# A change to a kernel

A Trainium2 kernel in raw Bass. Each change is traced through the code before it is run; then its result is given, and at the end why.

## The inputs

From the reference program:

~~~python
kernel_name = 'mk_seq_preln_d1_jaxref_r4_24ad5a'
_drawn_inputs = setup_inputs
def setup_inputs(seed: int=0):
    np.random.seed(seed)
    _w = jnp.asarray
    def _L0_attn_setup():
        import jax, jax.numpy as jnp
        import numpy as np
        import math
        DIM = 256
        NUM_HEADS = 16
        HEAD_DIM = DIM // NUM_HEADS
        MAX_BIAS = 8.0
        SCALE = HEAD_DIM ** (-0.5)
        def _alibi_slopes(n):
            def pow2(n):
                start = 2.0 ** (-2.0 ** (-(math.log2(n) - 3)))
                return [start * start ** i for i in range(n)]
            if math.log2(n).is_integer():
                return pow2(n)
            c = 2 ** math.floor(math.log2(n))
            return pow2(c) + _alibi_slopes(2 * c)[0::2][:n - c]
        def _rotate_half(t):
            t1, t2 = jnp.split(t, 2, axis=-1)
            return jnp.concatenate([-t2, t1], axis=-1)
        key = jax.random.key(seed)
        k1, k2, k3, k4 = jax.random.split(key, 4)
        B, N, C = (2, 512, DIM)
        x = jax.random.normal(k1, (B, N, C), dtype=jnp.float32)
        qkv_w = jax.random.normal(k2, (3 * C, C), dtype=jnp.float32) * C ** (-0.5)
        proj_w = jax.random.normal(k3, (C, C), dtype=jnp.float32) * C ** (-0.5)
        proj_b = jax.random.normal(k4, (C,), dtype=jnp.float32) * 0.01
        slopes = jnp.asarray(np.array(_alibi_slopes(NUM_HEADS), dtype=np.float32))
        return {'x': x, 'qkv_w': qkv_w, 'proj_w': proj_w, 'proj_b': proj_b, 'slopes': slopes}
    _L0_attn_in = _L0_attn_setup()
    def _L0_ffn_setup():
        import jax, jax.numpy as jnp
        import numpy as np
        key = jax.random.key(seed)
        k1, k2, k3, k4, k5 = jax.random.split(key, 5)
        d_in, d_out, r = (256, 256, 32)
        x = jax.random.normal(k1, (8, 2048, d_in), dtype=jnp.float32)
        W = jax.random.normal(k2, (d_out, d_in), dtype=jnp.float32) * (1.0 / np.sqrt(d_in))
        b = jax.random.normal(k3, (d_out,), dtype=jnp.float32) * 0.01
        V_r = jax.random.normal(k4, (d_in, r), dtype=jnp.float32) * (1.0 / np.sqrt(d_in))
        C = jax.random.normal(k5, (d_out, r), dtype=jnp.float32) * (1.0 / np.sqrt(r))
        return {'x': x, 'W': W, 'b': b, 'V_r': V_r, 'C': C}
    _L0_ffn_in = _L0_ffn_setup()
    _d = {'L0_attn_x': _L0_attn_in['x'], 'L0_attn_qkv_w': _L0_attn_in['qkv_w'], 'L0_attn_proj_w': _L0_attn_in['proj_w'], 'L0_attn_proj_b': _L0_attn_in['proj_b'], 'L0_attn_slopes': _L0_attn_in['slopes'], 'L0_ffn_W': _L0_ffn_in['W'], 'L0_ffn_b': _L0_ffn_in['b'], 'L0_ffn_V_r': _L0_ffn_in['V_r'], 'L0_ffn_C': _L0_ffn_in['C']}
    _x0 = _d['L0_attn_x']
    _d['L0_attn_x'] = jax.random.normal(jax.random.fold_in(jax.random.key(seed), 1), (32, 512, 256), dtype=_x0.dtype)
    del _x0
    return _d
def setup_inputs(seed=0):
    import zlib
    import numpy as np
    out = dict(_drawn_inputs(seed))
    spreads = {}
    factors = {'L0_attn_proj_b': 6.307, 'L0_ffn_b': 8.0}
    for name, (base, spread) in spreads.items():
        noise = np.random.default_rng([zlib.crc32(name.encode()), seed]).standard_normal(out[name].shape)
        drawn = base * np.exp(spread * noise) if base else spread * noise
        out[name] = jnp.asarray(drawn.astype(out[name].dtype))
    for name, factor in factors.items():
        out[name] = (out[name] * factor).astype(out[name].dtype)
    return out
~~~

## The kernel

This version passes the check below. Parts that the changes do not touch are left out, as marked.

~~~python
from contextlib import ExitStack
import numpy as np
import concourse.bass as bass
from concourse import mybir
F32 = mybir.dt.float32
F32R = mybir.dt.float32r
ALU = mybir.AluOpType
ACT = mybir.ActivationFunctionType
P = 128
NB, N, C = 32, 512, 256
H, D = 16, 16
T = N // P
KC = C // P
HG = 4
G = H // HG
NH = NB * H
R_LORA = 32
MAX_BIAS = 8.0
ROOT_C = float(C) ** 0.5
SCALE = float(D) ** -0.5
EPS = 1e-5
LOWEST = -3.0e38
PARTS = 3
BIAS_ROWS = 4 * (T - 1)
HALF = P // 2
QUARTERS, QUARTER = 4, 32
STEP = PARTS + 1
BIAS_ROW = PARTS
M_ROW = BIAS_ROW + STEP * BIAS_ROWS
M_ROWS = D - BIAS_ROWS
PAIRS = 4
FREE = (T - 1) * P
U_W = FREE + H * N
T_LAG, PV_LAG = 11, 12
QK = ((-24, (2, 1, 1)), (-21, (1, 1, 1, 1)), (-10, (2, 2)), (-4, (2, 1, 1)))
V = ((-8, (2, 2)), (-6, (2, 2)))
PROJ = ((66, (2, 2)), (68, (2, 2)))
FFN = ((82, (2, 2)), (84, (2, 2)))
XT, DEN, X2T = (-26, -25), (63, 64), (79, 80)
ROTATE = (-11, -9, -4, -1)
FIRST_SLOT = -21
SOONER = 6
END_SLOT = (NB - 1) * H + 45
def shape_constants():
    f = np.float32
    inv_freq = (f(1.0) / np.power(f(10000.0), np.arange(0, D, 2, dtype=f) / f(D))).astype(f)
    freqs = (np.arange(N, dtype=f)[:, None] * inv_freq[None, :]).astype(f)
    sin, cos = np.sin(freqs.astype(np.float64)).astype(f), np.cos(freqs.astype(np.float64)).astype(f)
    def rows(first, second):
        a = np.stack([first.T, second.T], 0)
        return np.broadcast_to(a[None, :, :, None, :], (2, 2, D // 2, PAIRS, N)).reshape(P, N).astype(f)
    q = np.arange(P, dtype=f)[:, None]
    before = np.minimum(np.arange(P, dtype=f)[None, :] - q, 0).astype(f)
# ... lines 54 to 66 left out
    def spread(a):
        return np.broadcast_to(a[None, :, None, :], (2, D, PAIRS, a.shape[-1])).reshape(P, -1)
# ... lines 69 to 82 left out
def layer(nc, x, qkv_w, proj_w, proj_b, slopes, w, wb, v_r, c_r, consts, out):
    ctx = ExitStack()
    with ctx:
        def sb(name, shape, dt=F32):
            return ctx.enter_context(nc.sbuf_tensor(name, shape, dt))
        def ps(name, shape, dt=F32):
            return ctx.enter_context(nc.psum_tensor(name, shape, dt))
        def sem(name):
            return ctx.enter_context(nc.semaphore(name))
# ... lines 92 to 123 left out
        at = sb("at", [P, 2, 2, PAIRS, 2, N], F32R)
# ... lines 125 to 127 left out
        max_t = sb("max_t", [2 * 8, N], F32R)
# ... lines 129 to 134 left out
        x_res = sb("x_res", [P, T, C])
        x1 = sb("x1", [P, T, C])
# ... lines 137 to 140 left out
        ps_misc = ps("ps_misc", [P, 512])
# ... lines 142 to 177 left out
        max_split = sem("max_split")
        max_turned = sem("max_turned")
        max_placed = sem("max_placed")
        t_done = sem("t_done")
        diag_done = sem("diag_done")
        exp_done = sem("exp_done")
        pv_done = sem("pv_done")
        o_copied = sem("o_copied")
        num_placed = sem("num_placed")
        den_placed = sem("den_placed")
        den_done = sem("den_done")
        attn_done = sem("attn_done")
        res_loaded = sem("res_loaded")
        res_biased = sem("res_biased")
        x1_done = sem("x1_done")
        x1_biased = sem("x1_biased")
        x2t_done = sem("x2t_done")
        y_done = sem("y_done")
        stored = sem("stored")
        misc_full = sem("misc_full")
        wld = pt[:, 0, :, :].rearrange("p a b -> p (a b)")
        wq_nat = wld[:, 0:6 * C].rearrange("p (a c) -> p a c", a=6)
        wld2 = pt[:, 1, :, :].rearrange("p a b -> p (a b)")
        proj_nat = wld2[:, 0:512].rearrange("p (a c) -> p a c", a=2)
        proj_turn = x_hat2[:, 0:4, :].rearrange("p a b -> p (a b)")[:, 0:512] \
            .rearrange("p (a k c) -> p a k c", a=2, k=KC)
        w_nat = wld2[:, 512:1024].rearrange("p (a c) -> p a c", a=2)
        vr_nat = wld2[:, 1024:1088].rearrange("p (a c) -> p a c", a=2)
        cr_nat = wld2[:, 1088:1152].rearrange("p (a c) -> p a c", a=2)
        before = wld2[:, 1152:1152 + P]
        q_rows = o_sb[0:2 * D, :, :].rearrange("p a b -> p (a b)")
        q_placed = x_res[0:2 * D, 2:4, :].rearrange("p a b -> p (a b)").bitcast(F32R)
        k_rows = x1[:, 0:2, :].rearrange("p a b -> p (a b)")
        k_whole = [x1[:, 2:4, :].rearrange("p a b -> p (a b)"), k_rows]
        k_high = [num[:, f, :] for f in range(2)]
        k_placed = [attn_t[:, f, :].bitcast(F32R) for f in range(2)]
# ... lines 214 to 237 left out
        full_at, fillings = {}, [0]
        emptied_by = {"s0": (max_done, T * NH), "s1": (max_done, T * NH)}
        def bank_of(kind, b, u):
            if b < NB - 1 or u == 0:
                return "misc"
            return {"den": "s0", "proj": "s1", "x2t": "s0", "ffn": "s1"}.get(kind, "misc")
        def bank_at(kind, b, u):
            bank = bank_of(kind, b, u)
            return ps_misc[:, :] if bank == "misc" else ps_s[:, int(bank[1]), :]
        def batch_at(slot, begin):
            b, off = divmod(slot - begin, H)
            return b if off == 0 and 0 <= b < NB else None
        def sooner_at(slot, begin):
            if slot == H + begin - SOONER:
                return 1
            b = batch_at(slot, begin)
            return None if b == 1 else b
        def group_at(slot, begin):
            gg, off = divmod(slot - begin, HG)
            return gg if off == 0 and 0 <= gg < NB * G else None
        def half_at(slot, begin):
            hb, off = divmod(slot - begin, 8)
            return hb if off == 0 and 0 <= hb < 2 * NB else None
        def due(half, begin, counts=(1,)):
            for i, count in enumerate(counts):
                b, off = divmod(half - begin - i, 2 * H)
                if off == 0 and 0 <= b < NB:
                    return b, range(sum(counts[:i]), sum(counts[:i]) + count)
            return None, ()
        def complete_at(half, begin, counts=(1,)):
            b, off = divmod(half - begin - len(counts) + 1, 2 * H)
            return b if off == 0 and 0 <= b < NB else None
        def chunk_complete(half):
            for c, piece in enumerate(QK):
                b = complete_at(half, *piece)
                if b is not None:
                    return 4 * b + c
            return None
        def chunk_rotated(slot):
            for c, begin in enumerate(ROTATE):
                b = batch_at(slot, begin)
                if b is not None:
                    return 4 * b + c
            return None
        def scores_bank(n, t):
            return ps_t[:, t, :] if n < T_LAG else ps_s[:, t % 2, :]
        def head_at(slot, begin):
            return slot - begin if 0 <= slot - begin < NH else None
        def operand(n, s):
            b, h = divmod(n, H)
            f, i, r = h // 8, h % 8 // 2, h % 2
            return at[r * HALF:(r + 1) * HALF, b % 2, f, i, s, :]
        def chunk_of(cc):
            b, c = divmod(cc, 4)
            return b, c // 2, c % 2
        def tensor_program():
            pe = nc.tensor
            def misc_bank(kind, b=0, u=0):
                bank = bank_of(kind, b, u)
                if bank in emptied_by:
                    emptied, count = emptied_by[bank]
                    pe.wait_ge(emptied, count)
                return bank_at(kind, b, u)
            def misc_filled(matmul, name, emptied, count):
                matmul.then_inc(misc_full, 1)
                fillings[0] += 1
                full_at[name] = fillings[0]
                emptied_by[bank_of(*name) if len(name) == 3 else "misc"] = (emptied, count)
            def turn_tokens(kind, b, kc, src, ready, ready_count, done):
                bank = misc_bank(kind, b, kc)
                if (kind, b, kc) == ("xt", 0, 0):
                    pe.wait_ge(first_xhat, 1)
                else:
                    pe.wait_ge(ready, ready_count)
                for t in range(T):
                    ins = pe.transpose(bank[:, t * P:(t + 1) * P], src[:, t, kc * P:(kc + 1) * P], ident[:, :])
                misc_filled(ins, (kind, b, kc), done, KC * b + kc + 1)
            def project_qk(cc, quarter, bank):
                b, f, s = chunk_of(cc)
                part, kc = divmod(quarter, KC)
                if quarter == 0 and cc % 4 == 0:
                    pe.wait_ge(xt_done, KC * (b + 1))
                columns = slice(part * C, (part + 1) * C)
                for q in range(QUARTERS):
                    col = s * C + f * P + q * QUARTER
                    ins = pe.matmul(bank[q * QUARTER:(q + 1) * QUARTER, columns], wqkv_t[:, kc, col:col + QUARTER],
                                    xt[:, kc, columns], start=(kc == 0), stop=(kc == KC - 1), skip_group_check=True)
                if quarter == 3:
                    misc_filled(ins, ("qk", cc), raw_done, cc + 1)
            def linear(quarter, bank, kind, b, u, src, weight, ready, ready_count, done):
                if u == 0 and quarter == 0:
                    pe.wait_ge(ready, ready_count)
                part, kc = divmod(quarter, KC)
                t = 2 * u + part
                for q in range(QUARTERS):
                    tok = t * P + q * QUARTER
                    ins = pe.matmul(bank[q * QUARTER:(q + 1) * QUARTER, part * C:(part + 1) * C],
                                    src[:, kc, tok:tok + QUARTER], weight[:, kc, :],
                                    start=(kc == 0), stop=(kc == KC - 1), skip_group_check=True)
                if quarter == 3:
                    misc_filled(ins, (kind, b, u), done, 2 * b + u + 1)
            def max_scores(n, t):
                k = T * n + t
                if t == 0 and n == 0:
                    pe.wait_ge(rows_placed, 16 * 3)
                if t == 0 and n == 8:
                    pe.wait_ge(rows_placed, 16 * 5)
                if t == 0 and n % H == 0 and n >= 2 * H:
                    pe.wait_ge(max_cleared, 32 * (n // H - 1))
                if t == 0 and n % 8 == 0:
                    pe.wait_ge(stacked, 16 * PARTS * (n // 8 + 1))
                if n < T_LAG:
                    if k >= T:
                        pe.wait_ge(max_done, k - T + 1)
                elif n > T_LAG or t >= 2:
                    pe.wait_ge(max_done, k - 1)
                pe.matmul(scores_bank(n, t), operand(n, 0)[:, t * P:(t + 1) * P], operand(n, 1),
                          start=True, stop=True).then_inc(s_done, 1)
            def exp_scores(n, j):
                if n % 8 == 0 and j == 0:
                    pe.wait_ge(max_placed, 32 * (n // 8 + 1))
                if n == 0:
                    pe.wait_ge(max_done, T * (T_LAG - 1) + j + 1)
                elif j % 2 == 0:
                    pe.wait_ge(exp_done, 2 * n + j // 2 - 1)
                pe.matmul(ps_t[:, j, :], operand(n, 1)[:, j * P:(j + 1) * P], operand(n, 0),
                          start=True, stop=True).then_inc(t_done, 1)
            def weighted_values(n, j):
# ... lines 366 to 377 left out
                if j == T - 1:
                    ins.then_inc(pv_done, 1)
            def max_rows(hb):
                bank = misc_bank("max")
                pe.wait_ge(max_split, hb + 1)
                for t in range(T):
                    ins = pe.transpose(bank[0:2 * 8, t * P:(t + 1) * P], max2[:, t, :], ident[:, :])
                misc_filled(ins, ("max", hb), max_turned, hb + 1)
            def spread_denominators(b, kc):
                bank = misc_bank("den", b, kc)
                if kc == 0:
                    pe.wait_ge(den_done, 2 * b + 2)
                for t in range(T):
                    for q in range(QUARTERS):
                        ins = pe.matmul(bank[q * QUARTER:(q + 1) * QUARTER, t * P:(t + 1) * P],
                                        spread_den[:, kc, t, q * QUARTER:(q + 1) * QUARTER], den[:, :],
                                        start=True, stop=True, skip_group_check=True)
                misc_filled(ins, ("den", b, kc), attn_done, KC * b + kc + 1)
            def turn_weights():
                pe.wait_ge(weights_loaded, 16 * len(weights))
                for kc in range(KC):
                    for a in range(6):
                        ins = pe.transpose(flat_t[:, (kc * 6 + a) * P:(kc * 6 + a + 1) * P],
                                           wq_nat[:, a, kc * P:(kc + 1) * P], ident[:, :])
                ins.then_inc(qkv_turned, 1)
            def turn_factors(kc):
                for a in range(2):
                    dst = flat_o[0:R_LORA, kc * C + a * P:kc * C + (a + 1) * P]
                    ins = pe.transpose(dst, (vr_nat, cr_nat)[kc][:, a, :], ident[:, :])
                if kc == 1:
                    ins.then_inc(prepared, 1)
            def finish_weights():
                pe.wait_ge(proj_ordered, 1)
                for kc in range(KC):
                    for a in range(2):
                        ins = pe.transpose(ps_s[:, kc, a * P:(a + 1) * P], proj_turn[:, a, kc, :], ident[:, :])
                ins.then_inc(weights_turned, 1)
                pe.wait_ge(prepared, 2)
                for kc in range(KC):
                    for a in range(2):
                        dst = flat_o[:, kc * C + a * P:kc * C + (a + 1) * P]
                        pe.matmul(dst, vc_t[:, kc * P:(kc + 1) * P], vc_t[:, C + a * P:C + (a + 1) * P],
                                  start=True, stop=False)
                        ins = pe.matmul(dst, w_nat[:, a, kc * P:(kc + 1) * P], ident[:, :], start=False, stop=True)
                ins.then_inc(prepared, 1)
            def keep_busy(count):
                for _ in range(count):
                    pe.matmul(ps_t[:, 0, :], ident[:, :], wqkv_t[:, 0, 0:N], start=True, stop=True)
            turn_weights()
            for slot in range(FIRST_SLOT, END_SLOT):
                n, nt, nv = head_at(slot, 0), head_at(slot, T_LAG), head_at(slot, PV_LAG)
                hb = half_at(slot, 8)
                if slot == -12:
                    pe.wait_ge(qkv_scaled, 1)
                if slot == -8:
                    finish_weights()
                if slot == -4:
                    pe.wait_ge(prepared, 5)
                    pe.wait_ge(act_weights, 1)
                if slot == (NB - 1) * H + 28:
                    keep_busy(4)
                if slot == (NB - 1) * H + 35:
                    keep_busy(7)
                if slot == (NB - 1) * H + 41:
                    keep_busy(1)
                for half in range(2):
                    now = 2 * slot + half
                    for t in (2 * half, 2 * half + 1):
                        if n is not None:
# ... lines 447 to 449 left out
                    for u in range(2):
                        b, quarters = due(now, *V[u])
                        for quarter in quarters:
                            if quarter == 0:
# ... lines 454 to 489 left out
        def vector_program():
            dve = nc.vector
            def scale_qkv_weight():
                dve.wait_ge(qkv_turned, 1)
                for kc in range(KC):
                    for chunk in range(4):
                        col = kc * 3 * C + chunk * P
                        src = flat_t[:, col:col + P].rearrange("p (i x d) -> p x d i", i=PAIRS, d=D // 2)
                        dst = wqkv_t[:, kc, chunk * P:(chunk + 1) * P].rearrange("p (x d i) -> p x d i", i=PAIRS, d=D // 2)
                        dve.tensor_scalar(dst, src, SCALE if chunk < 2 else 1.0, None, ALU.mult)
                for kc in range(KC):
                    ins = dve.tensor_copy(wqkv_t[:, kc, 2 * C:3 * C], flat_t[:, (3 * kc + 2) * C:(3 * kc + 3) * C])
                ins.then_inc(qkv_scaled, 1)
            def slope_parts():
                steps = [0]
                def then(instruction):
                    steps[0] += 1
                    instruction.then_inc(slope_step, 1)
                    dve.wait_ge(slope_step, steps[0])
                def rows_of(f):
                    then(dve.tensor_scalar(k_whole[f], k_rows, slope_of_row[:, f:f + 1], None, ALU.mult))
                    then(dve.tensor_copy(k_high[f].bitcast(F32R), k_whole[f]))
                    then(dve.tensor_tensor(k_whole[f], k_whole[f], k_high[f], ALU.subtract))
                    then(dve.tensor_scalar(k_high[f], k_high[f], pick[:, 0:1], None, ALU.mult))
                    dve.scalar_tensor_tensor(out=k_placed[f], in0=k_whole[f], scalar=pick[:, 1:2], in1=k_high[f],
                                             op0=ALU.mult, op1=ALU.add).then_inc(rows_done, 1)
                then(dve.tensor_scalar(slope8[:, :], slope8[:, :], MAX_BIAS, None, ALU.mult))
                for f in range(2):
# ... lines 518 to 525 left out
            def normalise_last():
                dve.wait_ge(rstd_done2, NB)
                dve.nop(nofuse=True)
                for t in range(2):
                    ins = dve.tensor_scalar(x_hat2[:, t, :], x1[:, t, :], minus_mean[:, 1, t:t + 1],
                                            rstd[:, 1, t:t + 1], ALU.add, ALU.mult)
                ins.then_inc(xhat_done2, 1)
            def row_maximum(n, t):
                hb, hh = divmod(n, 8)
# ... lines 535 to 541 left out
                off = FREE + h * N - t * P
                unused = early_junk[:, t, :] if n < T_LAG else junk[:, t % 2, :]
                dve.tensor_tensor_reduce(unused, scores_bank(n, t), alibi[:, off:off + N], 1.0, LOWEST,
                                         ALU.add, ALU.max, row_max[:, hb % 2, t, hh:hh + 1]).then_inc(max_done, 1)
            def diagonal_bias(n, pair):
                h = n % H
                dve.wait_ge(t_done, T * n + 2 * pair + 2)
                whole = ps_t[:, :, :]
                blocks = bass.AP(whole.tensor, whole.offset + 2 * pair * (N + P), [[T * N, P], [N + P, 2], [1, P]])
                table = diag[:, :].rearrange("p (o q) -> p o q", o=1).broadcast_to([P, 2, P])
                dve.scalar_tensor_tensor(out=blocks, in0=table, scalar=slope8[:, h:h + 1], in1=blocks,
                                         op0=ALU.mult, op1=ALU.add).then_inc(diag_done, 1)
            def denominators(b, half):
                if half == 0:
                    dve.wait_ge(den_placed, 16 * G * (b + 1))
                mine = slice(half * HALF, (half + 1) * HALF)
                dve.reciprocal(den[0:T * H, mine], den[0:T * H, mine]).then_inc(den_done, 1)
            def divide(b, kc):
                dve.wait_ge(misc_full, full_at["den", b, kc])
                if kc == 0:
                    dve.wait_ge(num_placed, 16 * T * G * (b + 1))
                    if b:
                        dve.wait_ge(x1_done, 2 * b)
                dve.tensor_tensor(attn_t[:, kc, :], bank_at("den", b, kc), num[:, kc, :], ALU.mult).then_inc(attn_done, 1)
            def add_linear(kind, b, u, dst, other, other_ready, done):
                dve.wait_ge(misc_full, full_at[kind, b, u])
                if u == 0:
                    dve.wait_ge(other_ready, b + 1)
                bank = bank_at(kind, b, u)
                two = slice(2 * u, 2 * u + 2)
                dve.tensor_tensor(dst[:, two, :], bank.rearrange("p (t c) -> p t c", t=2),
                                  other[:, two, :], ALU.add).then_inc(done, 1)
            dve.memset(spread_den[T * H:P, :, :, :], 0.0)
            dve.memset(den[T * H:P, :], 0.0)
            dve.memset(alibi[:, 0:U_W // 2], 0.0).then_inc(cleared, 1)
            dve.wait_ge(rows_loaded, 16 * len(rows))
            slope_parts()
            dve.wait_ge(weights_loaded, 16 * len(weights))
            for a in range(2):
                for kc in range(KC):
                    for g in range(2):
                        col = kc * P + g * HALF
                        src = proj_nat[:, a, col:col + HALF].rearrange("p (i d) -> p d i", i=HG)
                        dst = proj_turn[:, a, kc, g * HALF:(g + 1) * HALF].rearrange("p (d i) -> p d i", i=HG)
                        ins = dve.tensor_copy(dst, src)
            ins.then_inc(proj_ordered, 1)
            dve.wait_ge(prepared, 1)
            dve.tensor_copy(vc_t, flat_o[0:R_LORA, :]).then_inc(prepared, 1)
# ... lines 590 to 602 left out
            for s in range(2):
                dve.tensor_tensor(halves[:, s, 0, :], rope_a[:, s, :], swapped[:, s, :], ALU.add).then_inc(high_done, 1)
            for s in range(2):
                dve.tensor_tensor(rope_a[:, s, :], rope_a[:, s, :], swapped[:, s, :], ALU.add).then_inc(qk_done, 1)
            for s in range(2):
                dve.wait_ge(qk_done, s + 1)
                dve.tensor_tensor(halves[:, s, 1, :], rope_a[:, s, :], halves[:, s, 0, :].bitcast(F32),
                                  ALU.subtract).then_inc(low_done, 1)
            for slot in range(FIRST_SLOT, END_SLOT):
                n, nt = head_at(slot, 0), head_at(slot, T_LAG)
                for half in range(2):
                    if n is not None:
                        row_maximum(n, 2 * half)
                        row_maximum(n, 2 * half + 1)
                    for part in range(2):
                        b = batch_at(slot, (29, 30)[part])
                        if b is not None and half == 1 - part:
                            denominators(b, part)
                    now = 2 * slot + half
                    for kc in range(KC):
                        b = complete_at(now, DEN[kc])
                        if b is not None:
                            divide(b, kc)
                    for u in range(2):
                        b = complete_at(now, *PROJ[u])
                        if b is not None:
                            add_linear("proj", b, u, x1, x_res, res_biased, x1_done)
                        b = complete_at(now, *FFN[u])
                        if b is not None:
                            add_linear("ffn", b, u, y, y, x1_biased, y_done)
                    if nt is not None:
                        diagonal_bias(nt, half)
                if slot == (NB - 1) * H + 37:
                    normalise_last()
        def scalar_program():
            act = nc.scalar
            def copy_turned(kind, b, kc, dst, done):
                act.wait_ge(misc_full, full_at[kind, b, kc])
                act.activation(dst[:, kc, :], bank_at(kind, b, kc), ACT.Copy, scale=ROOT_C).then_inc(done, 1)
            def take_mean(b, t):
                if t == 0:
                    act.wait_ge(x_loaded, 16 * (b + 1))
                    if b >= 4:
                        act.wait_ge(stored, 16 * (b - 3))
                act.activation(x_hat[:, t, :], x_in[:, t, :], ACT.Copy, scale=-1.0 / C,
                               accum_out=minus_mean[:, 0, t:t + 1]).then_inc(mean_done, 1)
            def take_squares(b, t):
                act.wait_ge(mean_done, T * b + t + 1)
                act.activation(x_hat[:, t, :], x_in[:, t, :], ACT.Square, bias=minus_mean[:, 0, t:t + 1],
                               accum_out=squares[:, 0, t:t + 1]).then_inc(squares_done, 1)
            def take_mean2(b, t):
                if t % 2 == 0:
                    act.wait_ge(x1_done, 2 * b + t // 2 + 1)
                act.activation(x_hat2[:, t, :], x1[:, t, :], ACT.Copy, scale=-1.0 / C,
                               accum_out=minus_mean[:, 1, t:t + 1]).then_inc(mean_done2, 1)
            def take_squares2(b, t):
                act.wait_ge(mean_done2, T * b + t + 1)
                act.activation(x_hat2[:, t, :], x1[:, t, :], ACT.Square, bias=minus_mean[:, 1, t:t + 1],
                               accum_out=squares[:, 1, t:t + 1]).then_inc(squares_done2, 1)
            def place_v(b, u):
                act.wait_ge(misc_full, full_at["v", b, u])
                if b >= 2:
                    act.wait_ge(pv_done, H * (b - 1))
                dst = v_one[:, b % 2, 2 * u:2 * u + 2, :, :].rearrange("p t h e -> p (t h) e")[:, :, 0:D]
                act.copy(dst, ps_misc[:, :].rearrange("p (x d) -> p x d", d=D)).then_inc(v_staged, 1)
            def place_max(hb, r):
                b, f = divmod(hb, 2)
                row = r * HALF + M_ROW
                dst = at[row:row + STEP + 1:STEP, b % 2, f, :, 0, :]
                act.wait_ge(max_turned, hb + 1)
                act.dma_start(dst.bitcast(F32), max_t[8 * r:8 * r + 8, :].bitcast(F32)).then_inc(max_placed, 16)
            def empty_bank(now):
                slot, half = divmod(now, 2)
                hb = half_at(slot, 8)
                if hb is not None and half == 1:
                    act.wait_ge(misc_full, full_at["max", hb])
                    if hb:
                        act.wait_ge(max_placed, 32 * hb)
                    act.copy(max_t[:, :], ps_misc[0:2 * 8, :]).then_inc(max_turned, 1)
                cc = chunk_complete(now)
                if cc is not None:
                    act.wait_ge(misc_full, full_at["qk", cc])
                    if cc:
                        act.wait_ge(rope_done, cc)
                    act.copy(raw[:, :], ps_misc[:, :]).then_inc(raw_done, 1)
                for u in range(2):
                    b = complete_at(now, *V[u])
                    if b is not None:
                        place_v(b, u)
                for kc in range(KC):
                    b = complete_at(now, XT[kc])
                    if b is not None:
                        copy_turned("xt", b, kc, xt, xt_done)
                    b = complete_at(now, X2T[kc])
                    if b is not None:
                        if kc == 0:
                            act.wait_ge(xhat_done, min(b + 4, NB))
                        copy_turned("x2t", b, kc, x2t, x2t_done)
            def exponentials(n, pair):
                h = n % H
                act.wait_ge(diag_done, 2 * n + pair + 1)
                if pair == 0 and n >= 2:
                    act.wait_ge(pv_done, n - 1)
                act.activation(pt[:, h % 2, 2 * pair:2 * pair + 2, :], ps_t[:, 2 * pair:2 * pair + 2, :],
                               ACT.Exp).then_inc(exp_done, 1)
# ... lines 708 to 711 left out
            for slot in range(FIRST_SLOT, END_SLOT):
# ... lines 713 to 727 left out
                    take_squares(b, 3)
                b = batch_at(slot, 34)
                if b is not None:
                    take_mean2(b, 0)
                    take_mean2(b, 1)
                b = batch_at(slot, 36)
                if b is not None:
                    take_mean2(b, 2)
                    take_mean2(b, 3)
                if nt is not None:
                    exponentials(nt, 0)
                hb = half_at(slot, 9)
                if hb is not None:
                    place_max(hb, 1)
                empty_bank(2 * slot + 1)
                b = sooner_at(slot, -19)
                if b:
                    take_squares(b, 0)
                b = sooner_at(slot, -18)
                if b:
                    take_mean(b, 3)
                    take_squares(b, 2)
                b = batch_at(slot, 34)
                if b is not None:
                    take_squares2(b, 0)
# ... lines 753 to 755 left out
                    take_squares2(b, 2)
                    take_squares2(b, 3)
                gg = group_at(slot, PV_LAG + 3)
                if gg is not None:
                    act.wait_ge(pv_done, HG * (gg + 1))
                    if gg:
                        act.wait_ge(num_placed, 16 * T * gg)
                        act.wait_ge(den_placed, 16 * gg)
                    act.copy(o_sb[:, :, :], ps_o[:, :, :]).then_inc(o_copied, 1)
                if nt is not None:
                    exponentials(nt, 1)
                hb = half_at(slot, 8)
                if hb is not None:
                    place_max(hb, 0)
        def pool_program():
            pool = nc.gpsimd
            def over_channels(column):
                return column.rearrange("p (t o) -> p t o", o=1).broadcast_to([P, T, C])
            def deviation(b, ln, ready, veps, done):
                pool.wait_ge(ready, T * (b + 1))
                pool.tensor_tensor(var_eps[:, ln, :], squares[:, ln, :], eps[:, :], ALU.add).then_inc(veps, 1)
                pool.wait_ge(veps, b + 1)
                pool.tensor_tensor(rstd[:, ln, :], var_eps[:, ln, :], minus_half[:, :], ALU.pow).then_inc(done, 1)
            def centre(b, ln, src, dst, ready, done):
                pool.wait_ge(ready, b + 1)
                pool.tensor_tensor(dst[:, :, :], src[:, :, :], over_channels(minus_mean[:, ln, :]),
                                   ALU.add).then_inc(done, 1)
            def normalise(b, ln, dst, ready, done):
                pool.wait_ge(ready, b + 1)
                pool.tensor_tensor(dst[:, :, :], dst[:, :, :], over_channels(rstd[:, ln, :]),
                                   ALU.mult).then_inc(done, 1)
            def deviation1(b):
                deviation(b, 0, squares_done, veps_done, rstd_done)
            def centre1(b):
                centre(b, 0, x_in, x_hat, rstd_done, centred)
            def normalise1(b):
                normalise(b, 0, x_hat, centred, xhat_done)
            def normalise2(b):
                deviation(b, 1, squares_done2, veps_done2, rstd_done2)
                if b < NB - 1:
                    centre(b, 1, x1, x_hat2, rstd_done2, centred2)
                    normalise(b, 1, x_hat2, centred2, xhat_done2)
                else:
                    pool.wait_ge(rstd_done2, NB)
                    pool.tensor_tensor(x_hat2[:, 2:4, :], x1[:, 2:4, :], over_channels(minus_mean[:, 1, :])[:, 2:4, :],
                                       ALU.add).then_inc(centred2, 1)
                    pool.wait_ge(centred2, NB)
                    pool.tensor_tensor(x_hat2[:, 2:4, :], x_hat2[:, 2:4, :], over_channels(rstd[:, 1, :])[:, 2:4, :],
                                       ALU.mult).then_inc(xhat_done2, 1)
            def over_tokens(bias):
                return bias[:, :].rearrange("p (o c) -> p o c", o=1).broadcast_to([P, T, C])
            def split_max(hb):
                pool.wait_ge(max_done, 8 * T * (hb + 1))
                if hb:
                    pool.wait_ge(max_turned, hb)
                one = ones[:, :].rearrange("p (a b c) -> p a b c", a=1, b=1).broadcast_to([P, T, 2, PAIRS])
                src = row_max[:, hb % 2, :, :].rearrange("p t (i r) -> p t r i", r=2)
                dst = max2[:, :, :].rearrange("p t (r e i) -> p t r e i", r=2, e=2)
                pool.tensor_tensor(dst[:, :, :, 0, :].bitcast(F32R), src, one, ALU.mult).then_inc(max_high, 1)
                pool.wait_ge(max_high, hb + 1)
                pool.tensor_tensor(dst[:, :, :, 1, :], src, dst[:, :, :, 0, :], ALU.subtract).then_inc(max_split, 1)
            pool.memset(minus_half[:, :], -0.5)
            pool.memset(eps[:, :], C * EPS)
# ... lines 819 to 823 left out
            for kc in range(KC):
# ... lines 825 to 827 left out
                pool.tensor_tensor(x_hat[:, :, mine], x_in[:, :, mine], over_channels(minus_mean[:, 0, :])[:, :, mine],
                                   ALU.add).then_inc((first_centred, centred)[kc], 1)
                pool.wait_ge((first_centred, centred)[kc], 1)
                pool.tensor_tensor(x_hat[:, :, mine], x_hat[:, :, mine], over_channels(rstd[:, 0, :])[:, :, mine],
                                   ALU.mult).then_inc((first_xhat, xhat_done)[kc], 1)
            pool.wait_ge(tables_loaded, 16 * len(tables))
            for slot in range(FIRST_SLOT, END_SLOT):
# ... lines 835 to 885 left out
                if b is not None:
                    pool.wait_ge(res_loaded, 16 * (b + 1))
                    pool.tensor_tensor(x_res[:, :, :], x_res[:, :, :], over_tokens(proj_bias), ALU.add) \
                        .then_inc(res_biased, 1)
        def sync_program():
            sp = nc.sync
            def stack(hb, part, q_low, k_low):
                b, f = divmod(hb, 2)
                whole = halves[:, :, :, :]
                src = bass.AP(whole.tensor, whole.offset + q_low * N,
                              [[4 * N, P], [(2 + k_low - q_low) * N, 2], [1, N]]).bitcast(F32)
                sp.dma_start(at[part::STEP, b % 2, f, :, :, :].bitcast(F32).rearrange("x i s n -> x (i s) n"), src) \
                    .then_inc(stacked, 16)
            def clear_max(b):
                zeros = no_max.rearrange("x (o n) -> x o n", o=1).broadcast_to([M_ROWS, KC * PAIRS, N])
                for r in range(2):
                    row = r * HALF + M_ROW
                    dst = at[row:(r + 1) * HALF:STEP, b % 2, :, :, 0, :].bitcast(F32)
                    sp.dma_start(dst.rearrange("x f i n -> x (f i) n"), zeros).then_inc(max_cleared, 16)
            def place_fourth_rows(f):
                fourth = at[BIAS_ROW::STEP, :, :, :, :, :].bitcast(F32)
                sp.wait_ge(rows_done, f + 1)
                if f == 0:
                    sp.dma_start(fourth[:, :, :, :, 0, :].rearrange("x b f i n -> x (b f i) n"),
                                 q_placed.bitcast(F32).rearrange("x (o n) -> x o n", o=1)
                                 .broadcast_to([2 * D, 2 * KC * PAIRS, N])).then_inc(rows_placed, 16)
                for buf in range(2):
                    sp.dma_start(fourth[:, buf, f, :, 1, :], k_placed[f].bitcast(F32)).then_inc(rows_placed, 16)
            sp.dma_start(x_in[:, :, :], x[0].rearrange("(t p) c -> p t c", p=P)).then_inc(x_loaded, 16)
            for dst, src in rows:
                sp.dma_start(dst, src).then_inc(rows_loaded, 16)
            for dst, src in weights:
                sp.dma_start(dst, src).then_inc(weights_loaded, 16)
            for dst, src in tables:
                sp.dma_start(dst, src).then_inc(tables_loaded, 16)
            for slot in range(FIRST_SLOT, END_SLOT):
                if slot == FIRST_SLOT + 1:
                    b = 1
                else:
                    b = batch_at(slot, -21)
                if b and (b > 1 or slot < -H):
                    sp.wait_ge(xhat_done, b)
                    if b >= 4:
                        sp.wait_ge(y_done, 2 * (b - 3))
                    sp.dma_start(x_in[:, :, :], x[b].rearrange("(t p) c -> p t c", p=P)).then_inc(x_loaded, 16)
                if slot == FIRST_SLOT + 1:
                    place_fourth_rows(0)
                b = batch_at(slot, 43)
                if b is not None:
                    sp.wait_ge(y_done, 2 * (b + 1))
                    sp.dma_start(out[b].rearrange("(t p) c -> p t c", p=P), y[:, :, :]).then_inc(stored, 16)
                b = batch_at(slot, 22)
                if b is not None:
                    if b:
                        sp.wait_ge(x1_done, 2 * b)
                    sp.dma_start(x_res[:, :, :], x[b].rearrange("(t p) c -> p t c", p=P)).then_inc(res_loaded, 16)
                gg = group_at(slot, PV_LAG + 4)
                if gg is not None:
                    b, g = divmod(gg, G)
                    if b:
                        sp.wait_ge(attn_done, KC * b)
                    sp.wait_ge(o_copied, gg + 1)
                    sp.dma_start(den[g * T * HG:(g + 1) * T * HG, :], o_sb[D::32, :, :]).then_inc(den_placed, 16)
                    for t in range(T):
                        sp.dma_start(num[(g % 2) * HALF:(g % 2 + 1) * HALF, g // 2, t * P:(t + 1) * P],
                                     o_sb[32 * t:32 * t + D, :, :]).then_inc(num_placed, 16)
                hb = half_at(slot, -8)
                if hb is not None:
                    sp.wait_ge(turned_done, 2 * hb + 2)
                    if hb:
                        sp.wait_ge(qk_done, 2 * hb)
                    for r in range(2):
                        for e in range(2):
                            row, other = r * HALF + e * 32, r * HALF + (1 - e) * 32
                            sp.dma_start(swapped[row:row + 32, :, :], rope_b[other:other + 32, :, :]) \
                                .then_inc(swap_done, 16)
                hb = half_at(slot, -6)
                if hb is not None:
                    if hb >= 4:
                        sp.wait_ge(t_done, T * 8 * (hb - 3))
                    sp.wait_ge(high_done, 2 * hb + 2)
                    stack(hb, 0, 0, 0)
                b = batch_at(slot, -5)
                if b is not None and b >= 2:
                    sp.wait_ge(t_done, T * H * (b - 1))
                    clear_max(b)
                hb = half_at(slot, -4)
                if hb is not None:
                    sp.wait_ge(low_done, 2 * hb + 2)
                    stack(hb, 1, 1, 0)
                    stack(hb, 2, 0, 1)
                    if hb == 0:
                        place_fourth_rows(1)
            sp.wait_ge(stored, 16 * NB)
        tensor_program()
        vector_program()
# ... lines 982 to 984 left out
_INS = ["L0_attn_x", "L0_attn_qkv_w", "L0_attn_proj_w", "L0_attn_proj_b", "L0_attn_slopes",
        "L0_ffn_W", "L0_ffn_b", "L0_ffn_V_r", "L0_ffn_C"]
def kernel(**inputs):
# ... lines 988 to 993 left out
    for name in _INS:
        a = _np.ascontiguousarray(inputs[name])
        arrays[f"in_{name}_dram"] = a
        args.append(nc.dram_tensor(f"in_{name}_dram", a.shape, _mybir.dt.from_np(a.dtype),
                                   kind="ExternalInput").ap())
    for name, a in shape_constants().items():
        a = _np.ascontiguousarray(a)
        arrays[f"const_{name}_dram"] = a
        consts[name] = nc.dram_tensor(f"const_{name}_dram", a.shape, _mybir.dt.from_np(a.dtype),
                                      kind="ExternalInput").ap()
    out = nc.dram_tensor("out_dram", (NB, N, C), _mybir.dt.float32, kind="ExternalOutput").ap()
# ... lines 1005 to 1008 left out
~~~

## The check

Each version is built for the chip and then run in the instruction-level simulator with its race detector on. The run must end, and the outputs must be finite and agree with the reference within bounds. A version can fail by a data race, a semaphore race, a deadlock, NaN or inf, wrong values, a read of memory that it has not written, or a refusal by the build. The simulator fills memory that was never written with NaN and refuses most reads of bytes that still belong to an earlier tile. The race detector takes semaphore waits and drains, with what follows from them, as order. Queue order serves between TensorE's matmuls and transposes, except in the row-tile case below; on another engine it does not order a compute instruction's write after an earlier compute instruction's read, whatever the distance. It also counts as data races, when nothing orders them, two engines on one PSUM bank and 32-partition quadrant, reads included; two matmuls from different row tiles of one tiling mode into one bank and quadrant; and two Pool instructions in which different Q7 cores both read or both write the same 16 partitions, the cores being counted from each operand's start partition. A wait on an engine's compute instruction covers its earlier compute instructions. Most reads of SBUF or PSUM bytes last written under another tensor's name are refused, padding included.

## Change 1, to the kernel above

~~~diff
--- before.py
+++ after.py
@@ -34,7 +34,7 @@
 T_LAG, PV_LAG = 11, 12
 QK = ((-24, (2, 1, 1)), (-21, (1, 1, 1, 1)), (-10, (2, 2)), (-4, (2, 1, 1)))
 V = ((-8, (2, 2)), (-6, (2, 2)))
-PROJ = ((66, (2, 2)), (68, (2, 2)))
+PROJ = ((65, (2, 2)), (68, (2, 2)))
 FFN = ((82, (2, 2)), (84, (2, 2)))
 XT, DEN, X2T = (-26, -25), (63, 64), (79, 80)
 ROTATE = (-11, -9, -4, -1)
@@ -189,6 +189,7 @@
         attn_done = sem("attn_done")
         res_loaded = sem("res_loaded")
         res_biased = sem("res_biased")
+        proj_begun = sem("proj_begun")
         x1_done = sem("x1_done")
         x1_biased = sem("x1_biased")
         x2t_done = sem("x2t_done")
@@ -258,6 +259,17 @@
         def half_at(slot, begin):
             hb, off = divmod(slot - begin, 8)
             return hb if off == 0 and 0 <= hb < 2 * NB else None
+        def maxima_rows(hb, r):
+            b, f = divmod(hb, 2)
+            row = r * HALF + M_ROW
+            dst = at[row:row + STEP + 1:STEP, b % 2, f, :, 0, :]
+            return dst.bitcast(F32), max_t[8 * r:8 * r + 8, :].bitcast(F32)
+        def maxima_at(slot):
+            for second in range(2):
+                hb = half_at(slot, 8 + second)
+                if hb is not None and hb % 2 == second:
+                    return hb
+            return None
         def due(half, begin, counts=(1,)):
             for i, count in enumerate(counts):
                 b, off = divmod(half - begin - i, 2 * H)
@@ -334,8 +346,10 @@
                     ins = pe.matmul(bank[q * QUARTER:(q + 1) * QUARTER, part * C:(part + 1) * C],
                                     src[:, kc, tok:tok + QUARTER], weight[:, kc, :],
                                     start=(kc == 0), stop=(kc == KC - 1), skip_group_check=True)
+                if quarter == 1 and kind == "proj":
+                    ins.then_inc(proj_begun, 1)
                 if quarter == 3:
-                    misc_filled(ins, (kind, b, u), done, 2 * b + u + 1)
+                    misc_filled(ins, (kind, b, u), done, (2 * b + u + 1) * (2 if kind == "proj" else 1))
             def max_scores(n, t):
                 k = T * n + t
                 if t == 0 and n == 0:
@@ -426,7 +440,7 @@
             turn_weights()
             for slot in range(FIRST_SLOT, END_SLOT):
                 n, nt, nv = head_at(slot, 0), head_at(slot, T_LAG), head_at(slot, PV_LAG)
-                hb = half_at(slot, 8)
+                hb = maxima_at(slot)
                 if slot == -12:
                     pe.wait_ge(qkv_scaled, 1)
                 if slot == -8:
@@ -561,8 +575,18 @@
                 if kc == 0:
                     dve.wait_ge(num_placed, 16 * T * G * (b + 1))
                     if b:
-                        dve.wait_ge(x1_done, 2 * b)
+                        dve.wait_ge(x1_done, T * b)
                 dve.tensor_tensor(attn_t[:, kc, :], bank_at("den", b, kc), num[:, kc, :], ALU.mult).then_inc(attn_done, 1)
+            def add_projected(b, u, part):
+                if part == 0:
+                    dve.wait_ge(proj_begun, 2 * b + u + 1)
+                else:
+                    dve.wait_ge(misc_full, full_at["proj", b, u])
+                t = 2 * u + part
+                if t == 0:
+                    dve.wait_ge(res_biased, b + 1)
+                dve.tensor_tensor(x1[:, t, :], bank_at("proj", b, u)[:, part * C:(part + 1) * C], x_res[:, t, :],
+                                  ALU.add).then_inc(x1_done, 1)
             def add_linear(kind, b, u, dst, other, other_ready, done):
                 dve.wait_ge(misc_full, full_at[kind, b, u])
                 if u == 0:
@@ -624,9 +648,9 @@
                         if b is not None:
                             divide(b, kc)
                     for u in range(2):
-                        b = complete_at(now, *PROJ[u])
+                        b, quarters = due(now, *PROJ[u])
                         if b is not None:
-                            add_linear("proj", b, u, x1, x_res, res_biased, x1_done)
+                            add_projected(b, u, quarters[0] // 2)
                         b = complete_at(now, *FFN[u])
                         if b is not None:
                             add_linear("ffn", b, u, y, y, x1_biased, y_done)
@@ -651,8 +675,7 @@
                 act.activation(x_hat[:, t, :], x_in[:, t, :], ACT.Square, bias=minus_mean[:, 0, t:t + 1],
                                accum_out=squares[:, 0, t:t + 1]).then_inc(squares_done, 1)
             def take_mean2(b, t):
-                if t % 2 == 0:
-                    act.wait_ge(x1_done, 2 * b + t // 2 + 1)
+                act.wait_ge(x1_done, T * b + t + 1)
                 act.activation(x_hat2[:, t, :], x1[:, t, :], ACT.Copy, scale=-1.0 / C,
                                accum_out=minus_mean[:, 1, t:t + 1]).then_inc(mean_done2, 1)
             def take_squares2(b, t):
@@ -666,14 +689,12 @@
                 dst = v_one[:, b % 2, 2 * u:2 * u + 2, :, :].rearrange("p t h e -> p (t h) e")[:, :, 0:D]
                 act.copy(dst, ps_misc[:, :].rearrange("p (x d) -> p x d", d=D)).then_inc(v_staged, 1)
             def place_max(hb, r):
-                b, f = divmod(hb, 2)
-                row = r * HALF + M_ROW
-                dst = at[row:row + STEP + 1:STEP, b % 2, f, :, 0, :]
+                dst, src = maxima_rows(hb, r)
                 act.wait_ge(max_turned, hb + 1)
-                act.dma_start(dst.bitcast(F32), max_t[8 * r:8 * r + 8, :].bitcast(F32)).then_inc(max_placed, 16)
+                act.dma_start(dst, src).then_inc(max_placed, 16)
             def empty_bank(now):
                 slot, half = divmod(now, 2)
-                hb = half_at(slot, 8)
+                hb = maxima_at(slot)
                 if hb is not None and half == 1:
                     act.wait_ge(misc_full, full_at["max", hb])
                     if hb:
@@ -737,7 +758,7 @@
                 if nt is not None:
                     exponentials(nt, 0)
                 hb = half_at(slot, 9)
-                if hb is not None:
+                if hb is not None and hb % 2 == 0:
                     place_max(hb, 1)
                 empty_bank(2 * slot + 1)
                 b = sooner_at(slot, -19)
@@ -765,7 +786,7 @@
                 if nt is not None:
                     exponentials(nt, 1)
                 hb = half_at(slot, 8)
-                if hb is not None:
+                if hb is not None and hb % 2 == 0:
                     place_max(hb, 0)
         def pool_program():
             pool = nc.gpsimd
@@ -937,7 +958,7 @@
                 b = batch_at(slot, 22)
                 if b is not None:
                     if b:
-                        sp.wait_ge(x1_done, 2 * b)
+                        sp.wait_ge(x1_done, T * b)
                     sp.dma_start(x_res[:, :, :], x[b].rearrange("(t p) c -> p t c", p=P)).then_inc(res_loaded, 16)
                 gg = group_at(slot, PV_LAG + 4)
                 if gg is not None:
@@ -959,6 +980,12 @@
                             row, other = r * HALF + e * 32, r * HALF + (1 - e) * 32
                             sp.dma_start(swapped[row:row + 32, :, :], rope_b[other:other + 32, :, :]) \
                                 .then_inc(swap_done, 16)
+                hb = half_at(slot, 9)
+                if hb is not None and hb % 2 == 1:
+                    sp.wait_ge(max_turned, hb + 1)
+                    for r in range(2):
+                        dst, src = maxima_rows(hb, r)
+                        sp.dma_start(dst, src).then_inc(max_placed, 16)
                 hb = half_at(slot, -6)
                 if hb is not None:
                     if hb >= 4:
~~~

### Trace

1. Hunks in order.
- `PROJ` first start 66 → 65: PE and DVE schedule, bank `ps_misc` (`ps_s[:, 1, :]` for batch 31, u=1).
- New semaphore `proj_begun`.
- `maxima_rows`, `maxima_at`: addresses in `at` and `max_t`; odd hb move from slot 8+8hb to 9+8hb.
- `linear`: increments `proj_begun` at quarter 1; emptied count doubled for "proj".
- PE `hb = maxima_at(slot)`.
- `divide`: `x1_done` count 2b → 4b.
- `add_projected`: two DVE adds per (b, u), each over 256 columns of the bank, into `x1[:, t, :]`.
- DVE loop: calls it through `due`.
- `take_mean2`: waits 4b+t+1 for each t.
- `place_max`, `empty_bank`: use the helpers; ACT places only even hb.
- SP: `x1_done` wait 4b before the `x_res` load; places odd hb.

2. The projection schedule. `due(half, 65, (2, 2))` gives quarters 0, 1 at half 65+32b and quarters 2, 3 at 66+32b. For b=0 that is slot 32 half 1, then slot 33 half 0. The second unit, u=1, has halves 68 and 69, in slot 34. `divmod(quarter, KC)` makes quarters 0, 1 part 0 (columns 0:256, kc 0 and 1) and quarters 2, 3 part 1 (columns 256:512). For b=31 the halves are 1057 and 1058, slots 528 and 529; `END_SLOT` is 541, so they are run.

3. Does the maxima move make room? hb=3 used to be at slot 32; `maxima_at(33)` gives 3, since 33-9 = 24 = 8*3 and 3 is odd. `empty_bank` takes it in half 1, that is half 67, between 66 and 68. For even hb=4 slot 40 is kept. The PE call of `max_rows` stands in left-out lines, so its half on the PE side is not printed. No clash appears in what is printed.

4. Counts of `x1_done`. Each batch now adds four: u=0 parts 0, 1 and u=1 parts 0, 1. `misc_filled` gives (2b+u+1)*2: for b=0, 2 then 4; for b=31, u=1, 128. `divide` waits 4b and SP waits 4b, which is all of batch b-1. `take_mean2(b, t)` waits 4b+t+1, exactly the add into token block t. Any use of `x1_done` in left-out pool lines cannot be judged. The printed counts agree.

5. `proj_begun`. One increment per (b, u), on the last matmul of quarter 1, which is the last kc=0/1 step for columns 0:256. DVE waits 2b+u+1: 1 for the first unit, 2 for the second, 64 for the last. TensorE matmuls complete in program order, so part 0's sums are complete at that point. The values read are right. That settles the data but not the bank.

6. What does PE do while DVE reads part 0? The question is whether quarter 2 can write `bank[q*32:(q+1)*32, 256:512]` while `bank_at("proj", b, u)[:, 0:256]` is being read. Both lie in one 2 KiB bank: 512 fp32 columns, and the read spans 128 partitions, so all four quadrants. The Trainium skill says a TensorE write and a VectorE read in one bank and quadrant collide even at disjoint columns, and the check counts it as a data race. An order is needed from DVE's part 0 add to PE's quarter 2.

7. Search for that order in `linear`. Its only wait is `if u == 0 and quarter == 0`. `misc_filled` records the emptying count for the next filling only, and `misc_bank` waits for the previous filling, at the beginning of one. Nothing in `linear` between quarter 1 and quarter 2 waits on `x1_done`. Can a wait of another PE instruction carry it indirectly?

8. Indirect waits, b=0, PE slot 33 half 0 (n=33, nt=22, nv=21). `max_scores(33, 0)`: k=132, waits `max_done` 131, that is row maximum (32, 2). `max_scores(33, 1)`: k=133, waits 132, that is (32, 3). On DVE in slot 32 half 1 the order is row maxima (32, 2), (32, 3), then `add_projected(0, 0, 0)`, then `diagonal_bias(21, 1)`. Both row maxima stand before the add, so `max_done` does not cover it.

9. `exp_scores(22, 0)` waits `exp_done` 2*22+0-1 = 43, which is `exponentials(21, 0)`; that waits `diag_done` 43, `diagonal_bias(21, 0)` in DVE slot 32 half 0. It too is before the add. The first wait that covers it is `exp_scores(22, 2)` with 44, through `diagonal_bias(21, 1)`; j=2 belongs to half 1 of slot 33, after quarters 2, 3. `weighted_values(21, j)` has its waits in left-out lines; its j=0, 1 operands need only pair 0, count 43. A wait there for both pairs would hide the hole if it stood ahead of quarter 2, but none is printed.

10. Second unit, b=0: part 0 at half 68, slot 34 half 0; part 1 at half 69, slot 34 half 1. DVE half 0 of slot 34: row maxima (34, 0), (34, 1), add, `diagonal_bias(23, 0)`. PE half 1: `max_scores(34, 2)` has k=138, waits 137, that is (34, 0); `max_scores(34, 3)` waits 138, (34, 1). `exp_scores(23, 2)` waits 2*23+1-1 = 46, that is `exponentials(22, 1)`, whose `diagonal_bias(22, 1)` was in slot 33. All precede this add. Here even a wait for the whole of head 22 (count 46) in `weighted_values(22, j)` would not cover it. So unit 1 has no order under any plausible PV wait.

11. Is the overlap real in time as well? After row maximum (34, 1) DVE goes to the add, and the same `max_done` releases PE's score matmul ahead of quarter 2. Both then run towards one bank. For b=31, u=1 the bank is `ps_s[:, 1, :]`, the head scores have ended, and the waits are fewer still.

12. Remaining places. SP's odd `place_max` waits `max_turned` hb+1, the ACT copy of `max_t`; the next copy waits `max_placed` 32*hb. Even and odd placements are separated by those waits, so the shared semaphore has ordered increments. PE needs hb=3 at n=24, slot 35, after SP slot 33; SP's wait depends on nothing later in SP's queue. No deadlock is seen.

13. Operands of `add_projected`: one PSUM input [128, 256] fp32, one SBUF input, SBUF output; legal. `x_res` is guarded by `res_biased` b+1 at t=0.

14. Weighing. Counts, placement and addresses hold. The fault is DVE's part 0 read against PE's quarters 2 and 3 in one bank and all quadrants, unordered at half 69 even if left-out PV waits covered half 66. The values would still be right, so the forecast is a data race on the PSUM bank, met first in batch 0.

Verdict before the run: it fails with a data race (chance of passing: 9 in 100).

### Result

The version failed with a data race.

~~~text
PsumBankConflict: PSUM bank conflict (core 0): PE WRITE(ps_misc) and the earlier DVE READ(ps_misc) both use PSUM bank 7, partitions 0-31, and nothing orders them: the earlier instruction is DVE instruction #377 and engine PE is only synchronized with DVE instructions through #376.
Prior Instruction I-25233 : DVE TensorTensor wait:S[res_biased]>=1 out=[dt.float32@x1_set:[[1024, 128], [1, 256]]] in=[dt.float32@ps_misc_set:[[512, 128], [1, 256]], dt.float32@x_res_set:[[1024, 128], [1, 256]]] op=AluOpType.add  update:S[x1_done]++1
Current Instruction I-1288 :  PE Matmult out=[dt.float32@ps_misc_set+256:[[512, 32], [1, 256]]] in=[dt.float32@proj_t_set:[[512, 128], [1, 256]], dt.float32@attn_t_set+128:[[1024, 128], [1, 32]]] start_tensor_calc=True stop_tensor_calc=False tile_size=(128, 32) tile_position=(0, 0) 
~~~

## Trying a fix

Step 14 names the fault, and steps 6 to 10 locate it: DVE #377 is `add_projected` part 0, and I-1288, output offset 256 in `ps_misc`, is quarter 2. PE's order ends at #376. `linear` needs a wait on that add's `x1_done`, in both units.

~~~diff
--- before.py
+++ after.py
@@ -341,4 +341,6 @@
                     pe.wait_ge(ready, ready_count)
                 part, kc = divmod(quarter, KC)
+                if quarter == 2 and kind == "proj":
+                    pe.wait_ge(x1_done, 2 * (2 * b + u) + 1)
                 t = 2 * u + part
                 for q in range(QUARTERS):
~~~

Each unit adds twice to `x1_done`, so counts 1 and 3 in batch 0, up to 127 for the last unit, name exactly the part 0 add that must precede quarter 2. DVE reaches that add one half earlier and needs only `proj_begun` from quarter 1, so no cycle is seen. What remains is a left-out Pool wait that still counts two per batch, or a late `res_biased`. The closed order weighs more. Chance of passing: 86 in 100.

The patched version passed the check.

The run confirms that the order added before quarter 2 suffices in the simulator; the patched version was not run on a chip. The patch cures the fault and waits for no later add than part 0's. It gives up the overlap of that add with quarters 2 and 3. No other printed place needs mending. The forecast's "needs only `proj_begun` from quarter 1" is false at t=0, where the add also waits `res_biased`.

## Why change 1 failed

The deciding rule is that two engines may not use one PSUM bank and 32-partition quadrant unordered, disjoint columns included. It comes from the check and the Trainium skill's PSUM page. Before the change `add_linear` waited `misc_full`, raised by quarter 3, and the bank's next filling waited `x1_done`.

A chip would be harmed when the two overlap: the PSUM page measured a TensorE write against a VectorE read raising `PSUM_COLLISION`, with wrong data read.

The trace in hindsight. Steps 6 and 7 decided it, and step 8's order agrees with the message.

Step 5's "The values read are right" and step 14's "The values would still be right" are false for a chip when the two overlap: colliding reads mostly return wrong data. Whether the simulator's values stay right in the failing version was not shown.

Steps 9 and 10 rested on the left-out waits of `weighted_values`; step 10's "under any plausible PV wait" is a guess. The result settles step 9's doubt: unit 0 at half 66 already collides, so no unseen wait covers it. Step 9's "The first wait that covers it is `exp_scores(22, 2)`" overlooks `max_scores(33, 2)`. That call has k=134 and waits `max_done` 133, row maximum (33, 0), which DVE does after the add. It also belongs to half 1 of slot 33, after quarters 2 and 3, so it gives no order either. Unit 1 at half 69 was not run to a message, and the patch guards both units at once.

The odd-`hb` placement on SP, found sound in steps 3 and 12, stays in the patched version.

To carry over. When a change lets VectorE read part of a PSUM bank before the whole filling is done, look for a wait that holds TensorE's later writes to that bank and quadrant until the read ends. A semaphore for the finished columns orders the data but not the bank.
